# A change to a kernel

A Trainium2 kernel in raw Bass. Each change is traced through the code before it is run; then its result is given, and at the end why.

## The inputs

From the reference program:

~~~python
kernel_name = 'mk_metaformer_d1_conv_nhwc256_r4_10b186'
~~~

The reference program's inputs, by name, type and shape:

~~~text
x: float32 [32, 16, 16, 64]
L0_conv_w_q: float32 [1, 1, 64, 256]
L0_conv_w_k: float32 [1, 1, 64, 256]
L0_conv_w_v: float32 [1, 1, 64, 256]
L0_conv_w_local: float32 [3, 3, 256, 256]
L0_conv_b_local: float32 [256]
L0_conv_w_out: float32 [1, 1, 256, 64]
L0_conv_b_out: float32 [64]
L0_ffn_Wg: float32 [64, 8]
L0_ffn_bg: float32 [8]
L0_ffn_W1: float32 [8, 64, 256]
L0_ffn_b1: float32 [8, 256]
L0_ffn_W2: float32 [8, 256, 64]
L0_ffn_b2: float32 [8, 64]
~~~

## The kernel

This version passes the check below. Parts that the changes do not touch are left out, as marked.

~~~python
import numpy as np
import concourse.bass as bass
from concourse import mybir
from contextlib import ExitStack
F32 = mybir.dt.float32
F16 = mybir.dt.float16
U32 = mybir.dt.uint32
ACT = mybir.ActivationFunctionType
ALU = mybir.AluOpType
AX = mybir.AxisListType
B, HI, WI, C = 32, 16, 16, 64
HEADS, DK, WSZ = 8, 32, 8
HC = HEADS * DK
E, HID = 8, 256
P = 128
WT = WSZ * WSZ
NT = B * HI * WI // P
TG = 4
NG = NT // TG
GT = TG * P
IG = GT // (HI * WI)
PAIRS = HEADS // 2
EP = E // 2
TAPS = 9
PADW = WI + 2
CH = E * HID // P
EPS_C, EPS_T = 1e-6, 1e-5
SCALE = DK ** -0.5
XS = 16.0
WS = 16.0
def at(g, per, extra):
    i, off = g
    static = off * per + extra
    return static if i is None else i * (2 * per) + static
def sh(g, d):
    return (g[0], g[1] + d)
def real(g):
    return g[0] is not None or 0 <= g[1] < NG
def is_step(g, s):
    return g[0] is None and g[1] == s
def tile(g, u):
    return sh(g, u // TG), u % TG
def idx(g, per, extra=0):
    return at(g, per, extra)
def wait(eng, sem, value):
    if isinstance(value, int) and value <= 0:
        return
    eng.wait_ge(sem, value)
def steps(eng, body, first, last):
    for s in range(first, 4):
        body((None, s))
    with eng.Fori(2, NG // 2 - 1) as i:
        body((i, 0))
        body((i, 1))
    for s in range(NG - 2, last + 1):
        body((None, s))
def expert(c):
    return 2 * (c // 4) + c % 2, (c % 4) // 2
N2 = NT - 4 * TG
TP = (TAPS + 1) // 2
QT = NT // 4
GATE = 21
def program(nc, x, w_q, w_k, w_v, w_local, b_local, w_out, b_out, wg, bg, w1, b1, w2, b2, out):
    ctx = ExitStack()
    with ctx:
        def sb(name, shape, dt=F32):
            return ctx.enter_context(nc.sbuf_tensor(name, shape, dt))
        def sem(name):
            return ctx.enter_context(nc.semaphore(name))
        ident = sb("ident", [P, P])
# ... lines 71 to 76 left out
        wqT = sb("wqT", [DK, HEADS, 2, C])
        wkT = sb("wkT", [DK, HEADS, C])
        wvTh = sb("wvTh", [DK, HEADS, C])
        wvT = sb("wvT", [P, 2, C])
        wloc = sb("wloc", [P, 2, TAPS, HC])
        wo_sb = sb("wo_sb", [P, 2, C])
        wo_h = sb("wo_h", [DK, HEADS, C])
        vl = sb("vl", [P, TP, HC])
        vlT = sb("vlT", [P, TP, 2, P])
        rows = sb("rows", [23, P])
        cols = sb("cols", [P, 23])
        ybias = sb("ybias", [P, 1])
# ... lines 89 to 92 left out
        cv32 = sb("cv32", [C, TAPS * C])
        cv = sb("cv", [P, TAPS, 2, C], F16)
# ... lines 95 to 143 left out
        banks = [ctx.enter_context(nc.psum_tensor(f"bank{i}", [P, 512], F32)) for i in range(8)]
        wqkv_in = sem("wqkv_in")
        wout_in = sem("wout_in")
        wlocs = sem("wlocs")
        rows_in = sem("rows_in")
# ... lines 149 to 151 left out
        wT_done = sem("wT_done")
        qk_ready = sem("qk_ready")
        v_ready = sem("v_ready")
        g_done = sem("g_done")
        g_ready = sem("g_ready")
        wvo_done = sem("wvo_done")
        wvo_ready = sem("wvo_ready")
        vl_done = sem("vl_done")
        vl_ready = sem("vl_ready")
        cols_done = sem("cols_done")
        cols_ready = sem("cols_ready")
        vlT_done = sem("vlT_done")
        vlT_ready = sem("vlT_ready")
        cw_done = sem("cw_done")
        cw_ready = sem("cw_ready")
        ybias_ready = sem("ybias_ready")
        cv_ready = sem("cv_ready")
        cv_in = sem("cv_in")
        gatew_ready = sem("gatew_ready")
        dself = sem("dself")
# ... lines 172 to 225 left out
        out_tiles = out.rearrange("(t p) d -> p t d", p=P)
        dots = [banks[0], banks[1]]
        ptb, zb = banks[2], banks[3]
        attb = banks[4]
        BTA, BTB, X16, XT32, A0, A1, YT, A2, A3 = range(9)
        turn = [banks[5 + k % 3] for k in range(9)]
        a_turn = (A0, A1, A2, A3)
        hidb = [banks[i] for i in range(4)]
        outb = [banks[4], banks[5]]
        ring = [banks[6], banks[7]]
        vltb = [banks[0], banks[2], banks[3]]
        def w1_part(u):
            return slice(u * E * HID // 4, (u + 1) * E * HID // 4)
        def half(bank):
            return bank[:, 0:256].bitcast(F16)
        @block.sync
        def _(sp):
            sp.dma_start(wq_sb[:], w_q[0, 0]).then_inc(wqkv_in, 16)
            sp.dma_start(wk_sb[:], w_k[0, 0]).then_inc(wqkv_in, 16)
            sp.dma_start(wv_sb[:], w_v[0, 0]).then_inc(wqkv_in, 16)
            sp.dma_start(x_sb[:, 0:QT, :], x_tiles[:, 0:QT, :]).then_inc(xl[0], 16)
            for k in range(2):
                sp.dma_start(wloc[:, k], w_local.rearrange("a b i o -> i (a b) o")[k * P:(k + 1) * P]).then_inc(wlocs, 16)
            sp.dma_start(rows[0:16, :], b1.rearrange("e (k n) -> (e k) n", n=P)).then_inc(rows_in, 16)
            sp.dma_start(rows[16:20, :], b2.rearrange("(p e) n -> p (e n)", e=2)).then_inc(rows_in, 16)
            sp.dma_start(rows[20:22, :], b_local.rearrange("(k n) -> k n", n=P)).then_inc(rows_in, 16)
            for k in range(2):
                sp.dma_start(rows[22:23, k * C:(k + 1) * C], b_out.unsqueeze(0)).then_inc(rows_in, 16)
            for q in range(1, 4):
                sp.dma_start(x_sb[:, q * QT:(q + 1) * QT, :], x_tiles[:, q * QT:(q + 1) * QT, :]).then_inc(xl[q], 16)
            sp.dma_start(bg_sb[:], bg.unsqueeze(0).broadcast_to([P, E])).then_inc(ffnw, 16)
            for h in range(2):
                sp.dma_start(wg_sb[h * C:(h + 1) * C, :], wg).then_inc(ffnw, 16)
            for h in range(2):
                sp.dma_start(w1_sb[h * C:(h + 1) * C, :].rearrange("c (e n) -> c e n", e=E),
                             w1.rearrange("e c n -> c e n")).then_inc(ffnw, 16)
            sp.dma_start(w2_sb[:], w2.rearrange("e (k n) c -> n e k c", n=P)).then_inc(ffnw, 16)
            sp.wait_ge(cv_ready, 2)
            sp.dma_start(cv[C:P], cv[0:C]).then_inc(cv_in, 16)
            def body(g):
                prv = sh(g, -1)
                if real(prv):
                    b = prv[1] % 2
                    wait(sp, out_ready, at(prv, 1, 1))
                    sp.dma_start(out_tiles[:, bass.ds(idx(prv, TG), TG), :], ob[:, b]).then_inc(stored[b], 16)
            steps(sp, body, 0, NG)
            for b in range(2):
                sp.wait_ge(stored[b], 16 * (NG // 2))
        @block.gpsimd
        def _(pool):
            nc.gpsimd.memset(ident[:], 0.0).then_inc(pself, 1)
            nc.gpsimd.iota(iota8[:], [[1, E]], base=0, channel_multiplier=0,
                           allow_small_or_imprecise_dtypes=True).then_inc(idn, 1)
# ... lines 279 to 281 left out
            pool.wait_ge(idn, 2)
            nc.gpsimd.tensor_copy(ident16[:], ident[:]).then_inc(idn, 1)
            nc.gpsimd.memset(xsp[:], 0.0).then_inc(zeroed, 1)
            nc.gpsimd.memset(bd[:], 0.0).then_inc(zeroed, 1)
            def body(g):
                for u in range(TG):
                    t, v = tile(g, u)
                    if not real(t):
                        continue
                    wait(pool, rs_ready, at(t, TG, v + 1))
                    wait(pool, pt_done, at(t, TG, v - 1))
                    nc.gpsimd.tensor_tensor(pn[:, v % 2, :].rearrange("p (h j) -> p h j", h=HEADS), pe_[:, v % 2],
                                            rs[:, v % 2].unsqueeze(2).broadcast_to([P, HEADS, WT]),
                                            ALU.mult).then_inc(pn_ready, 1)
            steps(pool, body, 0, NG - 1)
            def experts(g):
                if not real(g):
                    return
                b = g[1] % 2
                wait(pool, f_done, at(g, 1, -1))
                wait(pool, yw_ready, at(g, EP, 2))
                nc.gpsimd.tensor_tensor(acc[:, b], yw[:, 0], yw[:, 1], ALU.add).then_inc(acc_ready, 1)
                for p in (2, 3):
                    wait(pool, yw_ready, at(g, EP, p + 1))
                    wait(pool, acc_ready, at(g, 3, p - 1))
                    nc.gpsimd.tensor_tensor(acc[:, b], acc[:, b], yw[:, p], ALU.add).then_inc(acc_ready, 1)
            steps(pool, experts, 0, NG - 1)
        @block.scalar
        def _(act):
            act.dma_start(wo_h[:], w_out[0, 0].rearrange("(h d) o -> d h o", d=DK)).then_inc(wout_in, 16)
            act.dma_start(wo_sb[:], w_out[0, 0].rearrange("(k i) o -> i k o", i=P)).then_inc(wout_in, 16)
            act.wait_ge(wT_done, 1)
            nc.scalar.copy(wkT[:], banks[1][0:DK, :].rearrange("p (h c) -> p h c", h=HEADS)).then_inc(qk_ready, 1)
            act.wait_ge(wT_done, 2)
            nc.scalar.copy(wvTh[:], banks[2][0:DK, :].rearrange("p (h c) -> p h c", h=HEADS)).then_inc(v_ready, 1)
            nc.scalar.copy(wvT[:], banks[3][:, 0:2 * C].rearrange("p (k c) -> p k c", k=2)).then_inc(v_ready, 1)
            act.wait_ge(sq_in, 1)
            nc.scalar.sqrt(vb[:, 0:QT], va[:, 0:QT]).then_inc(sq_done, 1)
            def gate_tanh(t):
                wait(act, gate_step, at(t, GATE, 7))
                nc.scalar.activation(th[:, t[1] % 2], gap[:, t[1] % 2], ACT.Tanh, scale=0.5).then_inc(tanh_ready, 1)
            def weights_out(t):
                wait(act, wt_done, at(t, 1, 1))
                wait(act, wb_done, at(t, EP, -EP))
                nc.scalar.copy(wdT[:, t[1] % 2], half(ring[1])[0:2 * E]).then_inc(wt_ready, 1)
            def spread_out(t, p):
                wait(act, wb_done, at(t, EP, p + 1))
                wait(act, yw_ready, at(t, EP, -EP))
                nc.scalar.copy(wb[:, t[1] % 2, p], ring[p % 2][:]).then_inc(wb_ready, 1)
            first = (None, 0)
            def body(g):
                nxt = sh(g, 1)
                if is_step(g, 0):
                    for j in range(2):
                        act.wait_ge(vl_done, j + 1)
                        nc.scalar.copy(vl[:, 2 * j:2 * j + 2], banks[2 + j][:].rearrange("p (m o) -> p m o", m=2)).then_inc(vl_ready, 1)
                    act.wait_ge(vl_done, 3)
                    nc.scalar.copy(vl[0:C, TP - 1], banks[4][0:C, 0:HC]).then_inc(vl_ready, 1)
                    for j in range(2):
                        act.wait_ge(vlT_done, j + 1)
                        nc.scalar.copy(vlT[:, 2 * j:2 * j + 2], vltb[j][:].rearrange("p (m a c) -> p m a c", m=2, a=2)).then_inc(vlT_ready, 1)
                    act.wait_ge(vlT_done, 3)
                    nc.scalar.copy(vlT[:, TP - 1, :, 0:C], vltb[2][:, 0:2 * C].rearrange("p (a c) -> p a c", a=2)).then_inc(vlT_ready, 1)
                    act.wait_ge(cw_done, 1)
                    nc.scalar.mul(cv32[:, 0:8 * C], banks[4][0:C, :], WS).then_inc(cw_ready, 1)
                    act.wait_ge(cw_done, 2)
                    nc.scalar.mul(cv32[:, 8 * C:], banks[3][0:C, 0:C], WS).then_inc(cw_ready, 1)
                for u in range(TG):
                    if real(nxt):
                        if u == 1:
                            wait(act, x16_done, at(nxt, 1, 1))
                            wait(act, conv_done, at(nxt, 1, -1))
                            if is_step(nxt, 0):
                                act.wait_ge(zeroed, 1)
                            b = nxt[1] % 2
                            src = half(turn[X16])
                            nc.scalar.copy(xsp[:, b, :, 1:1 + HI, 1:1 + WI],
                                           src.rearrange("p (m y c) -> p m y c", m=IG, y=HI)).then_inc(xsp_ready, 1)
                        if u in (2, 3):
                            for pr in (2 * (u - 2), 2 * (u - 2) + 1):
# ... lines 362 to 364 left out
                                dst = aa[:, nxt[1] % 2, pr, :].rearrange("p (n ty c) -> p ty n c", n=2, c=WSZ)
                                nc.scalar.mul(dst, src[:].rearrange("p (ty n c) -> p ty n c", n=2, c=WSZ),
                                              1.0 / WS).then_inc(a_ready, 1)
                    t, v = tile(g, u)
                    if real(t):
                        wait(act, sub_ready, at(t, TG, v + 1))
                        wait(act, pn_ready, at(t, TG, v - 1))
                        wait(act, sum_ready, at(t, TG, v - 1))
                        nc.scalar.activation(pe_[:, v % 2], sc[:, v % 2], ACT.Exp,
                                             scale=SCALE / XS / XS).then_inc(exp_ready, 1)
                    t, v = tile(g, u - 2)
                    if real(t):
                        wait(act, pt_done, at(t, TG, v + 1))
                        wait(act, z_done, at(t, TG, v - 1))
                        nc.scalar.copy(pt[:, v % 2], ptb[:].rearrange("p (a b) -> p a b", a=PAIRS)).then_inc(pt_ready, 1)
                    t, v = tile(g, u - 3)
                    if real(t):
                        wait(act, z_done, at(t, TG, v + 1))
                        wait(act, att_done, at(t, 1, -1))
                        nc.scalar.copy(zs[:, t[1] % 2, v], zb[:].rearrange("p (a b) -> p a b", a=PAIRS)).then_inc(z_ready, 1)
                    if is_step(g, NG) and u == 0:
                        gate_tanh(first)
                    if is_step(g, NG) and u == 2:
                        weights_out(first)
                    if is_step(g, 2) and u == 1:
                        act.wait_ge(sq_in, 2)
                        nc.scalar.sqrt(vb[:, QT:], va[:, QT:]).then_inc(sq_done, 1)
                    if is_step(g, NG - 2) and u == 1:
                        act.wait_ge(sq_in, 3)
                        nc.scalar.sqrt(vb[:, 0:N2], va[:, 0:N2]).then_inc(sq_done, 1)
                    if is_step(g, 3):
                        act.wait_ge(ffnw, 16 * 6)
                        nc.scalar.mul(w1_hi[:, w1_part(u)], w1_sb[:, w1_part(u)], WS).then_inc(w1_high, 1)
                    prv = sh(g, -1)
                    if u == TG - 1 and real(prv):
                        wait(act, att_done, at(prv, 1, 1))
                        wait(act, yt_done, at(prv, 1, -1))
                        nc.scalar.activation(ys[:, prv[1] % 2, :], attb[:], ACT.Identity, scale=1.0 / (XS * WS), bias=ybias[:, 0:1]).then_inc(y_ready, 1)
                    if is_step(g, NG) and u in (2, 3):
                        spread_out(first, 2 * (u - 2))
                        spread_out(first, 2 * (u - 2) + 1)
            steps(act, body, -1, NG)
            def experts(g):
# ... lines 408 to 411 left out
                for j in range(CH // 2):
                    if real(g):
                        for c in (2 * j, 2 * j + 1):
# ... lines 415 to 417 left out
                            nc.scalar.activation(hh[:, c % 4], hidb[c % 4][:], ACT.Gelu, scale=1.0 / (XS * WS),
                                                 bias=cols[:, 2 * e + k:2 * e + k + 1]).then_inc(gelu_ready, 1)
                    if j == 3 and real(nxt):
                        gate_tanh(nxt)
# ... lines 422 to 428 left out
        def _(dve):
            n = [0]
            def link(ins):
                n[0] += 1
                ins.then_inc(dself, 1)
                dve.wait_ge(dself, n[0])
            def variance(eps, lo, hi):
                me, qe, mo, qo = (st[:, lo:hi, k] for k in (1, 2, 4, 5))
                m, a, b_, v = (t[:, lo:hi] for t in (mean, va, vb, vc))
                link(nc.vector.tensor_tensor(m, me, mo, ALU.add))
                link(nc.vector.tensor_tensor(a, me, mo, ALU.subtract))
                link(nc.vector.tensor_tensor(b_, qe, qo, ALU.add))
                link(nc.vector.tensor_scalar(m, m, 0.5, None, ALU.mult))
                link(nc.vector.tensor_tensor(a, a, a, ALU.mult))
                link(nc.vector.tensor_scalar(b_, b_, 1.0 / C, eps, ALU.mult, ALU.add))
                link(nc.vector.scalar_tensor_tensor(v, a, 0.25, b_, ALU.mult, ALU.add))
                nc.vector.tensor_copy(a, v).then_inc(sq_in, 1)
            def rsqrt(count, lo, hi):
                r, a, b_, v = (t[:, lo:hi] for t in (rstd, va, vb, vc))
                dve.wait_ge(sq_done, count)
                link(nc.vector.reciprocal(r, b_))
                link(nc.vector.tensor_tensor(b_, r, r, ALU.mult))
                link(nc.vector.tensor_tensor(a, b_, v, ALU.mult))
                link(nc.vector.tensor_scalar(a, a, -0.5 * XS, 1.5 * XS, ALU.mult, ALU.add))
                link(nc.vector.tensor_tensor(r, r, a, ALU.mult))
            def statistics(lo, hi):
                dve.wait_ge(xl[lo // QT], 16)
                for v in range(lo, hi):
                    nc.vector.bn_stats(st[:, v, :], x_sb[:, v, :]).then_inc(st1_ready, 1)
            def split_g():
                dve.wait_ge(g_done, 1)
                link(nc.vector.tensor_scalar(g32[:], banks[4][:], WS, None, ALU.mult))
                link(nc.vector.tensor_copy(g_hi[:], g32[:]))
                nc.vector.tensor_tensor(g_lo[:], g32[:], g_hi[:], ALU.subtract).then_inc(g_ready, 1)
            dve.wait_ge(wT_done, 1)
            nc.vector.tensor_copy(wqT[:], banks[0][0:DK, :].rearrange("p (h c) -> p h c", h=HEADS)
                                  .unsqueeze(2).broadcast_to([DK, HEADS, 2, C])).then_inc(qk_ready, 1)
            statistics(0, QT)
            dve.wait_ge(st1_ready, QT)
            variance(EPS_C, 0, QT)
            rsqrt(1, 0, QT)
            def normalise(g, src, dup, hb):
                b = g[1] % 2
                for v in range(TG):
                    o = xn[:, b, v] if dup else xn[:, b, v, 0]
                    i = src[:, idx(g, TG, v), :]
                    if dup:
                        i = i.unsqueeze(1).broadcast_to([P, 2, C])
                    ins = nc.vector.tensor_scalar(o, i, mean[:, bass.ds(idx(g, TG, v), 1)],
                                                  rstd[:, bass.ds(idx(g, TG, v), 1)], ALU.subtract, ALU.mult)
# ... lines 479 to 482 left out
                nc.vector.tensor_tensor(hl[:, b, :, 1, :], xn[:, b, :, 0, :], hl[:, b, :, 0, :],
                                        ALU.subtract).then_inc(norm_ready, 1)
            def gate(t, residual_high=None):
                b = t[1] % 2
                done = [0]
                def step(ins):
                    done[0] += 1
                    ins.then_inc(gate_step, 1)
                def after():
                    wait(dve, gate_step, at(t, GATE, done[0]))
# ... lines 493 to 528 left out
            def second_xs(t):
                wait(dve, xt2_done, at(t, 1, 1))
                wait(dve, h_done, at(t, CH, -CH))
                nc.vector.tensor_copy(xs2[:, t[1] % 2], half(ring[0])).then_inc(xs2_ready, 1)
            first, second = (None, 0), (None, 1)
            def body(g):
                nxt, prv2, nn = sh(g, 1), sh(g, -2), sh(g, 2)
                if is_step(g, -1):
                    split_g()
                    dve.wait_ge(wvo_done, 1)
                    nc.vector.tensor_scalar(wvo[:], banks[0][:, 0:PAIRS * C].rearrange("p (a c) -> p a c", a=PAIRS),
                                            WS, None, ALU.mult).then_inc(wvo_ready, 1)
                if is_step(g, 0):
                    dve.wait_ge(cols_done, 1)
                    nc.vector.tensor_copy(cols[:], banks[1][:, 0:23]).then_inc(cols_ready, 1)
                    link(nc.vector.memset(ybias[:], 0.0))
                    dve.wait_ge(cw_done, 2)
                    dve.wait_ge(cols_ready, 1)
                    nc.vector.tensor_tensor(ybias[0:C, :], banks[1][0:C, 256:257], cols[0:C, 22:23], ALU.add).then_inc(ybias_ready, 1)
                    dve.wait_ge(cw_ready, 2)
                    cvt = cv32[:].rearrange("p (t c) -> p t c", t=TAPS)
                    nc.vector.tensor_copy(cv[0:C, :, 0, :], cvt).then_inc(cv_ready, 1)
                    dve.wait_ge(cv_ready, 1)
                    nc.vector.tensor_tensor(cv[0:C, :, 1, :], cvt, cv[0:C, :, 0, :], ALU.subtract).then_inc(cv_ready, 1)
                if is_step(g, 3):
                    dve.wait_ge(ffnw, 16 * 6)
                    link(nc.vector.tensor_scalar(wg_sb[:], wg_sb[:], WS, None, ALU.mult))
                    link(nc.vector.tensor_copy(wg_hl[:, 0], wg_sb[:]))
                    nc.vector.tensor_tensor(wg_hl[:, 1], wg_sb[:], wg_hl[:, 0], ALU.subtract).then_inc(gatew_ready, 1)
                    dve.wait_ge(idn, 3)
                    nc.vector.tensor_tensor(
                        sel[:].rearrange("k p (e c) -> k (p e) c", e=2),
                        ident[0:2 * E, 0:E].unsqueeze(2).broadcast_to([2 * E, E, C]),
                        ident[0:2 * E, E:2 * E].unsqueeze(2).broadcast_to([2 * E, E, C]), ALU.add).then_inc(gatew_ready, 1)
                for u in range(TG):
                    t, v = tile(g, u)
                    if real(t):
# ... lines 566 to 570 left out
                        nc.vector.tensor_tensor(sc[:, v % 2], src, mx[:, v % 2].unsqueeze(2).broadcast_to([P, HEADS, WT]),
                                                ALU.subtract).then_inc(sub_ready, 1)
                    t, v = tile(g, u - 1)
                    if real(t):
# ... lines 575 to 589 left out
                    if u == 2 and real(prv2):
# ... lines 591 to 594 left out
                        xd = x1[:, bass.ds(idx(prv2, TG), TG), :]
                        nc.vector.tensor_tensor(tmp[:, b], src[:, :, 0], xs, ALU.add).then_inc(x1_ready, 1)
                        wait(dve, x1_ready, at(prv2, 2, 1))
                        nc.vector.tensor_tensor(xd, src[:, :, 1], tmp[:, b], ALU.add).then_inc(x1_ready, 1)
                        wait(dve, x1_ready, at(prv2, 2, 2))
                        for v in range(TG):
                            ins = nc.vector.bn_stats(st[:, idx(prv2, TG, v), :], x1[:, idx(prv2, TG, v), :])
                        ins.then_inc(st_ready, 1)
                    if u == 0 and real(g):
                        for k in range(2):
                            wait(dve, bt_done, at(g, 2, k + 1))
                            wait(dve, z_done, at(g, TG, -TG))
                            nc.vector.tensor_copy(bt[:, g[1] % 2, k * TG:(k + 1) * TG],
                                                  turn[BTA + k][:].rearrange("p (a b) -> p a b", a=TG)).then_inc(bt_ready, 1)
                    if is_step(g, 3):
                        dve.wait_ge(w1_high, u + 1)
                        nc.vector.scalar_tensor_tensor(w1_lo[:, w1_part(u)], w1_sb[:, w1_part(u)], WS, w1_hi[:, w1_part(u)],
                                                       ALU.mult, ALU.subtract).then_inc(w1_ready, 1)
                    if is_step(g, 0) and u > 0:
                        statistics(QT + (u - 1) * QT // 2, QT + u * QT // 2)
                    if is_step(g, 1) and u < 3:
                        statistics(QT + (u + 3) * QT // 2, QT + (u + 4) * QT // 2)
                    if is_step(g, 2) and u == 0:
                        dve.wait_ge(st1_ready, NT)
                        variance(EPS_C, QT, NT)
                    if is_step(g, 2) and u == 2:
                        rsqrt(2, QT, NT)
                    if is_step(g, NG - 2) and u == 0:
                        dve.wait_ge(st_ready, N2 // TG)
# ... lines 624 to 639 left out
            def experts(g):
# ... lines 641 to 644 left out
                def pair_out(t, p):
                    wait(dve, ffn2_done, at(t, CH // 2, 2 * p + 2))
                    wait(dve, wb_ready, at(t, EP, p + 1))
                    wait(dve, acc_ready, at(t, 3, (-2, -2, -1, 0)[p]))
                    nc.vector.scalar_tensor_tensor(yw[:, p], outb[p % 2][:], cols[:, 16 + p:17 + p], wb[:, t[1] % 2, p],
                                                   ALU.add, ALU.mult).then_inc(yw_ready, 1)
                halves = ring[0][:].rearrange("p (t k c) -> p t k c", t=TG, k=2)
                def residual_high():
                    wait(dve, f_done, at(prv, 1, 1))
                    nc.vector.tensor_tensor(tmp[:, prv[1] % 2], halves[:, :, 0], x1[:, bass.ds(idx(prv, TG), TG), :],
                                            ALU.add).then_inc(o_step, 1)
                for j in range(CH // 2):
                    if j == 0:
# ... lines 658 to 665 left out
                    if j == 3:
# ... lines 667 to 670 left out
                        if real(prv):
                            b = prv[1] % 2
                            wait(dve, stored[b], at(sh(prv, -b), 8, 0))
                            wait(dve, o_step, at(prv, 1, 1))
                            nc.vector.tensor_tensor(ob[:, b], halves[:, :, 1], tmp[:, b], ALU.add).then_inc(out_ready, 1)
                    if j == 7 and real(nn):
                        wait(dve, xt2_done, at(nn, 1, -1))
# ... lines 678 to 680 left out
        def _(pe):
# ... lines 682 to 690 left out
            last.then_inc(wT_done, 1)
            pe.wait_ge(qk_ready, 2)
            for h in range(HEADS):
                last = nc.tensor.matmul(banks[4][:, h * C:(h + 1) * C], wqT[:, h].rearrange("p a c -> p (a c)"), wkT[:, h],
                                        start=True, stop=True)
            last.then_inc(g_done, 1)
            pe.wait_ge(v_ready, 2)
            pe.wait_ge(idn, 3)
            pe.wait_ge(wout_in, 32)
            for h in range(HEADS):
                o = (h % 2) * C
                last = nc.tensor.matmul(banks[0][o:o + C, (h // 2) * C:(h // 2 + 1) * C], wvTh[:, h], wo_h[:, h],
                                        start=True, stop=True)
            last.then_inc(wvo_done, 1)
            def conv_weights():
                pe.wait_ge(wlocs, 32)
                for j in range(2):
                    for hf in range(2):
                        for ic in range(2):
                            last = nc.tensor.matmul(banks[2 + j][hf * C:(hf + 1) * C, :], wvT[:, ic],
                                                    wloc[:, ic, 4 * j + hf:4 * j + hf + 3:2, :], start=(ic == 0), stop=(ic == 1))
                    last.then_inc(vl_done, 1)
                pe.wait_ge(g_ready, 1)
                for ic in range(2):
                    last = nc.tensor.matmul(banks[4][0:C, 0:HC], wvT[:, ic], wloc[:, ic, TAPS - 1], start=(ic == 0), stop=(ic == 1))
                last.then_inc(vl_done, 1)
                pe.wait_ge(rows_in, 16 * 5)
                nc.tensor.transpose(banks[1][:, 0:23], rows[:], ident[0:23, 0:23]).then_inc(cols_done, 1)
                pe.wait_ge(wvo_ready, 1)
                for m in range(TP):
                    pe.wait_ge(vl_ready, m // 2 + 1)
                    if m == 2:
                        pe.wait_ge(vl_ready, 3)
                    n = P if m < TP - 1 else C
                    for k in range(2):
                        o = (m % 2) * 2 * P + k * n
                        last = nc.tensor.transpose(vltb[m // 2][:, o:o + n], vl[0:n, m, k * P:(k + 1) * P], ident[0:n, 0:n])
                    if m % 2 == 1 or m == TP - 1:
                        last.then_inc(vlT_done, 1)
                pe.wait_ge(cols_ready, 1)
                for k in range(2):
                    nc.tensor.matmul(banks[1][0:C, 256:257], wo_sb[:, k], cols[:, 20 + k:21 + k], start=(k == 0), stop=(k == 1))
                for k in range(TAPS):
                    pe.wait_ge(vlT_ready, k // 4 + 1)
                    for oc in range(2):
                        last = nc.tensor.matmul(banks[4 if k < 8 else 3][0:C, (k % 8) * C:(k % 8 + 1) * C],
                                                vlT[:, k // 2, oc, (k % 2) * C:(k % 2 + 1) * C], wo_sb[:, oc],
                                                start=(oc == 0), stop=(oc == 1))
                    if k >= 7:
                        last.then_inc(cw_done, 1)
                pe.wait_ge(cw_ready, 2)
                pe.wait_ge(ybias_ready, 1)
            def do_a(nxt, pr):
                b = nxt[1] % 2
                bank = turn[a_turn[pr]]
                rhs = xsp[:, b, :, 1:1 + HI, 1:1 + WI]
                for hv, wsp in enumerate((g_hi, g_lo)):
                    last = nc.tensor.matmul(bank[:], wsp[:, pr * P:(pr + 1) * P], rhs, start=(hv == 0), stop=(hv == 1))
                last.then_inc(a_done, 1)
            def second_xt(t):
                wait(pe, norm_ready, at(t, 1, NG + 1))
                wait(pe, wb_ready, at(t, EP, -1))
                for k in range(TG):
                    last = nc.tensor.transpose(half(ring[0])[:, k * P:(k + 1) * P],
                                               hl[:, t[1] % 2, k].rearrange("p a c -> p (a c)"), ident16[:])
                last.then_inc(xt2_done, 1)
            def gate_logits(t):
                wait(pe, xs2_ready, at(t, 1, 1))
                wait(pe, wb_ready, at(t, EP, 0))
                for v in range(TG):
                    last = nc.tensor.matmul(ring[1][:, v * 2 * E:(v + 1) * 2 * E], xs2[:, t[1] % 2, v * P:(v + 1) * P],
                                            wg_hl[:].rearrange("p k e -> p (k e)"), start=True, stop=True)
                last.then_inc(gate_done, 1)
            def weights_t(t):
                wait(pe, gate_step, at(t, GATE, GATE))
                for k in range(TG):
                    last = nc.tensor.transpose(half(ring[1])[0:2 * E, k * P:(k + 1) * P],
                                               wdh[:, t[1] % 2, k].rearrange("p a e -> p (a e)"), ident16[:])
                last.then_inc(wt_done, 1)
            def spread(t, p):
                wait(pe, wt_ready, at(t, 1, 1))
                if p == 0:
                    wait(pe, out_ready, at(sh(t, -2), 1, 1))
                wait(pe, wb_ready, at(t, EP, p - 1))
                nc.tensor.matmul(ring[p % 2][:], sel[:, p], wdT[:, t[1] % 2], start=True, stop=True).then_inc(wb_done, 1)
            first = (None, 0)
            def body(g):
                nxt, prv, prv2 = sh(g, 1), sh(g, -1), sh(g, -2)
                if is_step(g, 0):
                    conv_weights()
                for u in range(TG):
                    t, v = tile(g, u)
                    if real(t):
                        b = t[1] % 2
                        if v == 0:
                            wait(pe, a_ready, at(t, PAIRS, PAIRS))
                            wait(pe, bd_ready, at(t, 2, 2))
                        wait(pe, sub_ready, at(t, TG, v - 1))
                        for pr in range(PAIRS):
                            for w in range(2):
                                last = nc.tensor.matmul(
                                    dots[v % 2][w * WT:(w + 1) * WT, pr * P:(pr + 1) * P],
                                    aa[:, b, pr, w * TG * WT + v * WT:w * TG * WT + (v + 1) * WT],
                                    bd[:, b, 2 * v + w].rearrange("p a j -> p (a j)"), start=True, stop=True)
                        last.then_inc(dots_done, 1)
# ... lines 796 to 828 left out
                    if u == 2:
                        if real(nxt):
                            if is_step(nxt, 0):
                                pe.wait_ge(g_ready, 1)
                            wait(pe, xsp_ready, at(nxt, 1, 1))
                            wait(pe, bt_ready, at(nxt, 2, 0))
# ... lines 835 to 854 left out
                    if u == 3:
# ... lines 856 to 860 left out
                        if real(prv):
                            wait(pe, z_ready, at(prv, TG, TG))
                            for k in range(2):
                                for hf in range(2):
                                    pr = 2 * hf + k
                                    last = nc.tensor.matmul(attb[hf * C:(hf + 1) * C, :], wvo[:, pr], zs[:, prv[1] % 2, :, pr, :],
                                                            start=False, stop=(k == 1), skip_group_check=True)
                            last.then_inc(att_done, 1)
                    t, v = tile(g, u - 2)
                    if real(t):
                        wait(pe, pn_ready, at(t, TG, v + 1))
                        wait(pe, pt_ready, at(t, TG, v))
                        for pr in range(PAIRS):
                            last = nc.tensor.transpose(ptb[:, pr * P:(pr + 1) * P], pn[:, v % 2, pr * P:(pr + 1) * P], ident[:])
                        last.then_inc(pt_done, 1)
                    t, v = tile(g, u - 3)
# ... lines 877 to 892 left out
                def ffn2(t, j):
                    for c in (2 * j, 2 * j + 1):
                        e, k = expert(c)
                        hf = (e % 2) * C
                        wait(pe, gelu_ready, at(t, CH, c + 1))
                        if k == 0 and c % 2 == 0:
                            wait(pe, yw_ready, at(t, EP, c // 4 - 1))
                        last = nc.tensor.matmul(outb[(c // 4) % 2][hf:hf + C, :], w2_sb[:, e, k], hh[:, c % 4],
                                                start=(k == 0), stop=(k == 1))
                    last.then_inc(ffn2_done, 1)
# ... lines 903 to 935 left out
_INS = ['x', 'L0_conv_w_q', 'L0_conv_w_k', 'L0_conv_w_v', 'L0_conv_w_local', 'L0_conv_b_local', 'L0_conv_w_out',
        'L0_conv_b_out', 'L0_ffn_Wg', 'L0_ffn_bg', 'L0_ffn_W1', 'L0_ffn_b1', 'L0_ffn_W2', 'L0_ffn_b2']
def kernel(**inputs):
# ... lines 939 to 942 left out
    for name in _INS:
# ... lines 944 to 947 left out
        args.append(nc.dram_tensor(f"in_{name}", a.shape, mybir.dt.from_np(a.dtype), kind="ExternalInput").ap())
    args.append(nc.dram_tensor("out", (B * HI * WI, C), F32, kind="ExternalOutput").ap())
# ... lines 950 to 953 left out
~~~

## The check

Each version is built for the chip and then run in the instruction-level simulator with its race detector on. The run must end, and the outputs must be finite and agree with the reference within bounds. A version can fail by a data race, a semaphore race, a deadlock, NaN or inf, wrong values, a read of memory that it has not written, or a refusal by the build. The simulator fills memory that was never written with NaN and refuses most reads of bytes that still belong to an earlier tile.

## Change 1, to the kernel above

~~~diff
--- before.py
+++ after.py
@@ -162,6 +162,7 @@
         cols_ready = sem("cols_ready")
         vlT_done = sem("vlT_done")
         vlT_ready = sem("vlT_ready")
+        ybias_done = sem("ybias_done")
         cw_done = sem("cw_done")
         cw_ready = sem("cw_ready")
         ybias_ready = sem("ybias_ready")
@@ -233,7 +234,8 @@
         hidb = [banks[i] for i in range(4)]
         outb = [banks[4], banks[5]]
         ring = [banks[6], banks[7]]
-        vltb = [banks[0], banks[2], banks[3]]
+        vlb = [banks[4], banks[3], banks[4]]
+        vltb = [banks[3], banks[4], banks[3]]
         def w1_part(u):
             return slice(u * E * HID // 4, (u + 1) * E * HID // 4)
         def half(bank):
@@ -244,13 +246,13 @@
             sp.dma_start(wk_sb[:], w_k[0, 0]).then_inc(wqkv_in, 16)
             sp.dma_start(wv_sb[:], w_v[0, 0]).then_inc(wqkv_in, 16)
             sp.dma_start(x_sb[:, 0:QT, :], x_tiles[:, 0:QT, :]).then_inc(xl[0], 16)
-            for k in range(2):
-                sp.dma_start(wloc[:, k], w_local.rearrange("a b i o -> i (a b) o")[k * P:(k + 1) * P]).then_inc(wlocs, 16)
             sp.dma_start(rows[0:16, :], b1.rearrange("e (k n) -> (e k) n", n=P)).then_inc(rows_in, 16)
             sp.dma_start(rows[16:20, :], b2.rearrange("(p e) n -> p (e n)", e=2)).then_inc(rows_in, 16)
             sp.dma_start(rows[20:22, :], b_local.rearrange("(k n) -> k n", n=P)).then_inc(rows_in, 16)
             for k in range(2):
                 sp.dma_start(rows[22:23, k * C:(k + 1) * C], b_out.unsqueeze(0)).then_inc(rows_in, 16)
+            for k in range(2):
+                sp.dma_start(wloc[:, k], w_local.rearrange("a b i o -> i (a b) o")[k * P:(k + 1) * P]).then_inc(wlocs, 16)
             for q in range(1, 4):
                 sp.dma_start(x_sb[:, q * QT:(q + 1) * QT, :], x_tiles[:, q * QT:(q + 1) * QT, :]).then_inc(xl[q], 16)
             sp.dma_start(bg_sb[:], bg.unsqueeze(0).broadcast_to([P, E])).then_inc(ffnw, 16)
@@ -311,7 +313,8 @@
             act.dma_start(wo_h[:], w_out[0, 0].rearrange("(h d) o -> d h o", d=DK)).then_inc(wout_in, 16)
             act.dma_start(wo_sb[:], w_out[0, 0].rearrange("(k i) o -> i k o", i=P)).then_inc(wout_in, 16)
             act.wait_ge(wT_done, 1)
-            nc.scalar.copy(wkT[:], banks[1][0:DK, :].rearrange("p (h c) -> p h c", h=HEADS)).then_inc(qk_ready, 1)
+            nc.scalar.copy(wqT[:], banks[0][0:DK, :].rearrange("p (h c) -> p h c", h=HEADS)
+                           .unsqueeze(2).broadcast_to([DK, HEADS, 2, C])).then_inc(qk_ready, 1)
             act.wait_ge(wT_done, 2)
             nc.scalar.copy(wvTh[:], banks[2][0:DK, :].rearrange("p (h c) -> p h c", h=HEADS)).then_inc(v_ready, 1)
             nc.scalar.copy(wvT[:], banks[3][:, 0:2 * C].rearrange("p (k c) -> p k c", k=2)).then_inc(v_ready, 1)
@@ -329,23 +332,28 @@
                 wait(act, yw_ready, at(t, EP, -EP))
                 nc.scalar.copy(wb[:, t[1] % 2, p], ring[p % 2][:]).then_inc(wb_ready, 1)
             first = (None, 0)
+            def conv_weights_out(u):
+                if u == 0:
+                    for j in range(2):
+                        act.wait_ge(vl_done, j + 1)
+                        nc.scalar.copy(vl[:, 2 * j:2 * j + 2], vlb[j][:].rearrange("p (m o) -> p m o", m=2)).then_inc(vl_ready, 1)
+                if u == 1:
+                    act.wait_ge(vl_done, 3)
+                    nc.scalar.copy(vl[0:C, TP - 1], vlb[2][0:C, 0:HC]).then_inc(vl_ready, 1)
+                for j in range(2):
+                    if u == j + 1:
+                        act.wait_ge(vlT_done, j + 1)
+                        nc.scalar.copy(vlT[:, 2 * j:2 * j + 2], vltb[j][:].rearrange("p (m a c) -> p m a c", m=2, a=2)).then_inc(vlT_ready, 1)
+                if u == 2:
+                    act.wait_ge(vlT_done, 3)
+                    nc.scalar.copy(vlT[:, TP - 1, :, 0:C], vltb[2][:, 0:2 * C].rearrange("p (a c) -> p a c", a=2)).then_inc(vlT_ready, 1)
+                if u == 3:
+                    act.wait_ge(cw_done, 1)
+                    nc.scalar.mul(cv32[:, 8 * C:], banks[3][0:C, 0:C], WS).then_inc(cw_ready, 1)
+                    act.wait_ge(cw_done, 2)
+                    nc.scalar.mul(cv32[:, 0:8 * C], banks[4][0:C, :], WS).then_inc(cw_ready, 1)
             def body(g):
                 nxt = sh(g, 1)
-                if is_step(g, 0):
-                    for j in range(2):
-                        act.wait_ge(vl_done, j + 1)
-                        nc.scalar.copy(vl[:, 2 * j:2 * j + 2], banks[2 + j][:].rearrange("p (m o) -> p m o", m=2)).then_inc(vl_ready, 1)
-                    act.wait_ge(vl_done, 3)
-                    nc.scalar.copy(vl[0:C, TP - 1], banks[4][0:C, 0:HC]).then_inc(vl_ready, 1)
-                    for j in range(2):
-                        act.wait_ge(vlT_done, j + 1)
-                        nc.scalar.copy(vlT[:, 2 * j:2 * j + 2], vltb[j][:].rearrange("p (m a c) -> p m a c", m=2, a=2)).then_inc(vlT_ready, 1)
-                    act.wait_ge(vlT_done, 3)
-                    nc.scalar.copy(vlT[:, TP - 1, :, 0:C], vltb[2][:, 0:2 * C].rearrange("p (a c) -> p a c", a=2)).then_inc(vlT_ready, 1)
-                    act.wait_ge(cw_done, 1)
-                    nc.scalar.mul(cv32[:, 0:8 * C], banks[4][0:C, :], WS).then_inc(cw_ready, 1)
-                    act.wait_ge(cw_done, 2)
-                    nc.scalar.mul(cv32[:, 8 * C:], banks[3][0:C, 0:C], WS).then_inc(cw_ready, 1)
                 for u in range(TG):
                     if real(nxt):
                         if u == 1:
@@ -386,6 +394,8 @@
                         gate_tanh(first)
                     if is_step(g, NG) and u == 2:
                         weights_out(first)
+                    if is_step(g, 0):
+                        conv_weights_out(u)
                     if is_step(g, 2) and u == 1:
                         act.wait_ge(sq_in, 2)
                         nc.scalar.sqrt(vb[:, QT:], va[:, QT:]).then_inc(sq_done, 1)
@@ -461,8 +471,7 @@
                 link(nc.vector.tensor_copy(g_hi[:], g32[:]))
                 nc.vector.tensor_tensor(g_lo[:], g32[:], g_hi[:], ALU.subtract).then_inc(g_ready, 1)
             dve.wait_ge(wT_done, 1)
-            nc.vector.tensor_copy(wqT[:], banks[0][0:DK, :].rearrange("p (h c) -> p h c", h=HEADS)
-                                  .unsqueeze(2).broadcast_to([DK, HEADS, 2, C])).then_inc(qk_ready, 1)
+            nc.vector.tensor_copy(wkT[:], banks[1][0:DK, :].rearrange("p (h c) -> p h c", h=HEADS)).then_inc(qk_ready, 1)
             statistics(0, QT)
             dve.wait_ge(st1_ready, QT)
             variance(EPS_C, 0, QT)
@@ -538,18 +547,6 @@
                     dve.wait_ge(wvo_done, 1)
                     nc.vector.tensor_scalar(wvo[:], banks[0][:, 0:PAIRS * C].rearrange("p (a c) -> p a c", a=PAIRS),
                                             WS, None, ALU.mult).then_inc(wvo_ready, 1)
-                if is_step(g, 0):
-                    dve.wait_ge(cols_done, 1)
-                    nc.vector.tensor_copy(cols[:], banks[1][:, 0:23]).then_inc(cols_ready, 1)
-                    link(nc.vector.memset(ybias[:], 0.0))
-                    dve.wait_ge(cw_done, 2)
-                    dve.wait_ge(cols_ready, 1)
-                    nc.vector.tensor_tensor(ybias[0:C, :], banks[1][0:C, 256:257], cols[0:C, 22:23], ALU.add).then_inc(ybias_ready, 1)
-                    dve.wait_ge(cw_ready, 2)
-                    cvt = cv32[:].rearrange("p (t c) -> p t c", t=TAPS)
-                    nc.vector.tensor_copy(cv[0:C, :, 0, :], cvt).then_inc(cv_ready, 1)
-                    dve.wait_ge(cv_ready, 1)
-                    nc.vector.tensor_tensor(cv[0:C, :, 1, :], cvt, cv[0:C, :, 0, :], ALU.subtract).then_inc(cv_ready, 1)
                 if is_step(g, 3):
                     dve.wait_ge(ffnw, 16 * 6)
                     link(nc.vector.tensor_scalar(wg_sb[:], wg_sb[:], WS, None, ALU.mult))
@@ -606,14 +603,28 @@
                             wait(dve, z_done, at(g, TG, -TG))
                             nc.vector.tensor_copy(bt[:, g[1] % 2, k * TG:(k + 1) * TG],
                                                   turn[BTA + k][:].rearrange("p (a b) -> p a b", a=TG)).then_inc(bt_ready, 1)
+                    if is_step(g, -1) and u == 3:
+                        dve.wait_ge(cols_done, 1)
+                        nc.vector.tensor_copy(cols[:], banks[1][:, 0:23]).then_inc(cols_ready, 1)
+                    if is_step(g, 0) and u == 0:
+                        link(nc.vector.memset(ybias[:], 0.0))
+                        dve.wait_ge(ybias_done, 1)
+                        dve.wait_ge(cols_ready, 1)
+                        nc.vector.tensor_tensor(ybias[0:C, :], banks[1][0:C, 256:257], cols[0:C, 22:23], ALU.add).then_inc(ybias_ready, 1)
+                    if is_step(g, 1) and u == 0:
+                        dve.wait_ge(cw_ready, 2)
+                        cvt = cv32[:].rearrange("p (t c) -> p t c", t=TAPS)
+                        nc.vector.tensor_copy(cv[0:C, :, 0, :], cvt).then_inc(cv_ready, 1)
+                        dve.wait_ge(cv_ready, 1)
+                        nc.vector.tensor_tensor(cv[0:C, :, 1, :], cvt, cv[0:C, :, 0, :], ALU.subtract).then_inc(cv_ready, 1)
                     if is_step(g, 3):
                         dve.wait_ge(w1_high, u + 1)
                         nc.vector.scalar_tensor_tensor(w1_lo[:, w1_part(u)], w1_sb[:, w1_part(u)], WS, w1_hi[:, w1_part(u)],
                                                        ALU.mult, ALU.subtract).then_inc(w1_ready, 1)
                     if is_step(g, 0) and u > 0:
                         statistics(QT + (u - 1) * QT // 2, QT + u * QT // 2)
-                    if is_step(g, 1) and u < 3:
-                        statistics(QT + (u + 3) * QT // 2, QT + (u + 4) * QT // 2)
+                    if is_step(g, 1) and u > 0:
+                        statistics(QT + (u + 2) * QT // 2, QT + (u + 3) * QT // 2)
                     if is_step(g, 2) and u == 0:
                         dve.wait_ge(st1_ready, NT)
                         variance(EPS_C, QT, NT)
@@ -702,44 +713,41 @@
                 last = nc.tensor.matmul(banks[0][o:o + C, (h // 2) * C:(h // 2 + 1) * C], wvTh[:, h], wo_h[:, h],
                                         start=True, stop=True)
             last.then_inc(wvo_done, 1)
-            def conv_weights():
-                pe.wait_ge(wlocs, 32)
-                for j in range(2):
-                    for hf in range(2):
-                        for ic in range(2):
-                            last = nc.tensor.matmul(banks[2 + j][hf * C:(hf + 1) * C, :], wvT[:, ic],
-                                                    wloc[:, ic, 4 * j + hf:4 * j + hf + 3:2, :], start=(ic == 0), stop=(ic == 1))
+            def conv_weights(u):
+                if u == 0:
+                    pe.wait_ge(wlocs, 32)
+                    for j in range(2):
+                        for hf in range(2):
+                            for ic in range(2):
+                                last = nc.tensor.matmul(vlb[j][hf * C:(hf + 1) * C, :], wvT[:, ic],
+                                                        wloc[:, ic, 4 * j + hf:4 * j + hf + 3:2, :], start=(ic == 0), stop=(ic == 1))
+                        last.then_inc(vl_done, 1)
+                if u == 1:
+                    pe.wait_ge(vl_ready, 1)
+                    for ic in range(2):
+                        last = nc.tensor.matmul(vlb[2][0:C, 0:HC], wvT[:, ic], wloc[:, ic, TAPS - 1], start=(ic == 0), stop=(ic == 1))
                     last.then_inc(vl_done, 1)
-                pe.wait_ge(g_ready, 1)
-                for ic in range(2):
-                    last = nc.tensor.matmul(banks[4][0:C, 0:HC], wvT[:, ic], wloc[:, ic, TAPS - 1], start=(ic == 0), stop=(ic == 1))
-                last.then_inc(vl_done, 1)
-                pe.wait_ge(rows_in, 16 * 5)
-                nc.tensor.transpose(banks[1][:, 0:23], rows[:], ident[0:23, 0:23]).then_inc(cols_done, 1)
-                pe.wait_ge(wvo_ready, 1)
-                for m in range(TP):
-                    pe.wait_ge(vl_ready, m // 2 + 1)
-                    if m == 2:
-                        pe.wait_ge(vl_ready, 3)
-                    n = P if m < TP - 1 else C
-                    for k in range(2):
-                        o = (m % 2) * 2 * P + k * n
-                        last = nc.tensor.transpose(vltb[m // 2][:, o:o + n], vl[0:n, m, k * P:(k + 1) * P], ident[0:n, 0:n])
-                    if m % 2 == 1 or m == TP - 1:
+                for j in range(3):
+                    if (j == 0 and u == 1) or (j > 0 and u == 2):
+                        pe.wait_ge(vl_ready, min(j + 2, 3))
+                        if j == 2:
+                            pe.wait_ge(vlT_ready, 1)
+                        for m in range(2 * j, min(2 * j + 2, TP)):
+                            n = P if m < TP - 1 else C
+                            for k in range(2):
+                                o = (m % 2) * 2 * P + k * n
+                                last = nc.tensor.transpose(vltb[j][:, o:o + n], vl[0:n, m, k * P:(k + 1) * P], ident[0:n, 0:n])
                         last.then_inc(vlT_done, 1)
-                pe.wait_ge(cols_ready, 1)
-                for k in range(2):
-                    nc.tensor.matmul(banks[1][0:C, 256:257], wo_sb[:, k], cols[:, 20 + k:21 + k], start=(k == 0), stop=(k == 1))
-                for k in range(TAPS):
-                    pe.wait_ge(vlT_ready, k // 4 + 1)
-                    for oc in range(2):
-                        last = nc.tensor.matmul(banks[4 if k < 8 else 3][0:C, (k % 8) * C:(k % 8 + 1) * C],
-                                                vlT[:, k // 2, oc, (k % 2) * C:(k % 2 + 1) * C], wo_sb[:, oc],
-                                                start=(oc == 0), stop=(oc == 1))
-                    if k >= 7:
-                        last.then_inc(cw_done, 1)
-                pe.wait_ge(cw_ready, 2)
-                pe.wait_ge(ybias_ready, 1)
+                if u == 3:
+                    pe.wait_ge(vlT_ready, 3)
+                    for k in [TAPS - 1] + list(range(TAPS - 1)):
+                        for oc in range(2):
+                            last = nc.tensor.matmul(banks[4 if k < 8 else 3][0:C, (k % 8) * C:(k % 8 + 1) * C],
+                                                    vlT[:, k // 2, oc, (k % 2) * C:(k % 2 + 1) * C], wo_sb[:, oc],
+                                                    start=(oc == 0), stop=(oc == 1))
+                        if k >= 7:
+                            last.then_inc(cw_done, 1)
+                    pe.wait_ge(cw_ready, 1)
             def do_a(nxt, pr):
                 b = nxt[1] % 2
                 bank = turn[a_turn[pr]]
@@ -776,8 +784,6 @@
             first = (None, 0)
             def body(g):
                 nxt, prv, prv2 = sh(g, 1), sh(g, -1), sh(g, -2)
-                if is_step(g, 0):
-                    conv_weights()
                 for u in range(TG):
                     t, v = tile(g, u)
                     if real(t):
@@ -786,6 +792,8 @@
                             wait(pe, a_ready, at(t, PAIRS, PAIRS))
                             wait(pe, bd_ready, at(t, 2, 2))
                         wait(pe, sub_ready, at(t, TG, v - 1))
+                        if is_step(t, 0) and v == 1:
+                            pe.wait_ge(ybias_ready, 1)
                         for pr in range(PAIRS):
                             for w in range(2):
                                 last = nc.tensor.matmul(
@@ -866,6 +874,17 @@
                                     last = nc.tensor.matmul(attb[hf * C:(hf + 1) * C, :], wvo[:, pr], zs[:, prv[1] % 2, :, pr, :],
                                                             start=False, stop=(k == 1), skip_group_check=True)
                             last.then_inc(att_done, 1)
+                    if is_step(g, -1) and u == 3:
+                        pe.wait_ge(rows_in, 16 * 5)
+                        nc.tensor.transpose(banks[1][:, 0:23], rows[:], ident[0:23, 0:23]).then_inc(cols_done, 1)
+                    if is_step(g, 0):
+                        if u == 0:
+                            pe.wait_ge(cols_ready, 1)
+                            for k in range(2):
+                                last = nc.tensor.matmul(banks[1][0:C, 256:257], wo_sb[:, k], cols[:, 20 + k:21 + k],
+                                                        start=(k == 0), stop=(k == 1))
+                            last.then_inc(ybias_done, 1)
+                        conv_weights(u)
                     t, v = tile(g, u - 2)
                     if real(t):
                         wait(pe, pn_ready, at(t, TG, v + 1))
~~~

### Trace

1. The diff, hunk by hunk.
- New semaphore `ybias_done`.
- `vlb` = banks 4, 3, 4. `vltb` = banks 3, 4, 3 (was 0, 2, 3).
- SP: the `wloc` loads move behind the `rows` loads.
- ACT copies `wqT` from bank 0. DVE copies `wkT` from bank 1. The engines are swapped.
- ACT: the block at the head of step 0 becomes `conv_weights_out(u)`, called late in each `u` of step 0. The order of the two `cw_done` reads is reversed.
- DVE: the `cols` copy moves to step -1, u=3; `ybias` to step 0, u=0; `cv` to step 1, u=0. The `statistics` calls of step 1 shift to u=1..3.
- PE: `conv_weights(u)` is spread over step 0. The waits on `g_ready`, `wvo_ready` and `cw_ready` 2 leave it, and a new wait on `cw_ready` 1 stands at u=3. The wait on `ybias_ready` moves before the dots of tile 1. The `cols` transpose moves to step -1, u=3.

2. Swapped copies. ACT waits `wT_done` 1 and reads bank 0; DVE waits the same and reads bank 1. Each increments `qk_ready` once, and PE waits `qk_ready` 2 before reading `wqT` and `wkT`. The broadcast source covers [DK, HEADS, 2, C], the shape of `wqT`. Both engines may read PSUM. Closed by `pe.wait_ge(qk_ready, 2)`.

3. DMA order. `rows_in` still totals 80 and `wlocs` 32, each with a full wait. Each wait asks for the complete count of its own semaphore, so moving the starts changes nothing but time.

4. Statistics. Step 1 used u=0,1,2 with offsets u+3; now u=1,2,3 with u+2. With QT=16, u=1 gives 40 to 48 and u=3 gives 56 to 64. The same ranges result, before `st1_ready` NT in step 2.

5. Does PE overwrite bank 4 while DVE still reads G? `conv_weights(0)` has no `g_ready` wait of its own. In step -1, u=2, `if is_step(nxt, 0): pe.wait_ge(g_ready, 1)` runs earlier on PE, and the `g32` read is linked before the increment. That line closes it.

6. Is bank 0 free for the dots of tile 0 without `wvo_ready`? The `wvo` read stands at the head of DVE's step -1. The dots wait for `bd_ready`, whose increment is in left-out lines. No printed ACT or Pool line increments it, and the values come late in step -1. This looks ordered through DVE's queue, but the printed lines do not settle it completely.

7. Bank 1. The `cols` transpose follows `qk_ready` 2. DVE waits `cols_done` and copies, and PE waits `cols_ready` before the `ybias` matmuls. DVE waits `ybias_done`, adds, and increments `ybias_ready`. PE waits for that at tile 1 before writing `dots[1]`, which is bank 1. Access order is sound. Whether DVE's preceding `bt_done` wait is met by PE's u=0 is in left-out lines.

8. `conv_weights`, u=0. PE fills bank 4 (j=0) and bank 3 (j=1), raising `vl_done` to 2. ACT at u=0 first waits `sub_ready` 1 for its exp, then reaches `conv_weights_out(0)`, copies both banks and raises `vl_ready` to 2. PE's dots of tile 0 come before its block, so the subtraction can proceed.

9. u=1. PE waits `ybias_ready`, issues the dots of tile 1, then waits `vl_ready` 1 and refills bank 4, making `vl_done` 3. With j=0 it waits `vl_ready` 2, so bank 3 is drained, and transposes m=0,1 into it, making `vlT_done` 1. ACT copies `vl[0:C, TP - 1]`, making `vl_ready` 3, and then bank 3, making `vlT_ready` 1.

10. u=2. PE waits `vl_ready` 3 and writes m=2,3 into bank 4. It waits `vlT_ready` 1 and writes m=4 into bank 3, making `vlT_done` 3. PE then continues to `tile(g, 0)` and makes `pt_done` 1. ACT at u=2 stands, before it reaches `conv_weights_out(2)`, at `wait(act, pt_done, at(t, TG, v + 1))`, which is 1. PE's block at u=2 needs only increments from ACT's u=1, so this passes. ACT then copies both banks, making `vlT_ready` 3.

11. u=3, the same question with the numbers. PE's block sits before `t, v = tile(g, u - 2)`. It waits `vlT_ready` 3, which is met. It issues k=8 into bank 3 (`cw_done` 1), then k=0..7 into bank 4 (`cw_done` 2). Then it executes `pe.wait_ge(cw_ready, 1)`. Who raises `cw_ready`? Only the two `nc.scalar.mul(cv32...)` lines in `conv_weights_out(3)`.

12. Where is ACT? Within u=3 the order is: a-copies for `nxt`, exp of tile 3, then `tile(g, u - 2)` with g=(None,0), giving v=1. That tile is real, and the wait is `pt_done` >= `at((None,0), 4, 2)` = 2. Next, `tile(g, 0)` waits `z_done` >= 1. Only then, past the `is_step(g, NG)` tests, comes `if is_step(g, 0): conv_weights_out(u)`.

13. Can `pt_done` be 2 by then? PE raises it once per tile after four transposes, in the block after `conv_weights(u)`. Step -1 has no real tile for u-2, and step 0 with u=0,1 gives group -1, not real. So u=2 makes it 1, and the second increment needs PE to pass `cw_ready` 1 at u=3. ACT needs `pt_done` 2 before it can raise `cw_ready`. PE waits for ACT and ACT waits for PE. The same holds for `z_done` 1, since PE's tile u-3 work also lies behind that wait.

14. Is there a way out? ACT runs its stream in order, and the multiply sits behind the blocked wait in the same stream. In the old code ACT's whole block stood at the head of step 0, before any `pt_done` or `z_done` wait. The left-out PE lines between the two printed places cannot release ACT, because the transposes that raise `pt_done` are printed. The cycle is on every schedule.

15. Later places, briefly. `cv` is made in step 1, u=0 after `cw_ready` 2, and SP waits `cv_ready` 2. The reuse of bank 4 as `attb` would rest on `cv_in` in left-out lines. None of this is reached: DVE stalls too once it needs tiles beyond those finished.

16. Weighing. The bank handoffs among 3 and 4 are each guarded by the right count. The removed `wvo_ready` wait is only a possible worry and appears covered. The circular wait at step 0, u=3 between `cw_ready` 1 on PE and `pt_done` 2 on ACT is certain. The forecast is a deadlock in step 0, before any output is stored.

Verdict before the run: it deadlocks (chance of passing: 3 in 100).

### Result

The version deadlocked.

~~~text
DeadlockException: Deadlock detected!
simulate(): machine quiescent with 10 timeline(s) still parked — deadlock:
  Core 0: ACT waits for PE, PE waits for ACT.
  The program has branches, so an instruction said to be still to come may never run.
  Core 0: ACT is stuck at I-412 (TensorCopy, kernel.py:387): pt_done (Sem153) is 1 and must be >= 2. PE I-3519 (Matmult, kernel.py:893) would add 1, but comes 4 instructions after I-3515, where PE is stuck; 30 more instructions would add to it.
  Core 0: PE is stuck at I-3515 (EventSemaphore, just before kernel.py:893): cw_ready (Sem125) is 0 and must be >= 1. ACT I-416 (Activation, kernel.py:352) would add 1, but comes 2 instructions after I-412, where ACT is stuck; 1 more instruction would add to it.
  Core 0: SP is stuck at I-73 (DMACopy, kernel.py:266): cv_ready (Sem127) is 0 and must be >= 2. DVE I-1699 (TensorCopy, kernel.py:617) would add 1, but comes 8 instructions after I-1685, where DVE is stuck; 1 more instruction would add to it.
  Core 0: PL is stuck at I-135 (EventSemaphore, just before kernel.py:295): rs_ready (Sem151) is 3 and must be >= 4. DVE I-1693 (Reciprocal, kernel.py:576) would add 1, but comes 5 instructions aft
~~~

## Trying a fix

Steps 11 to 13 found it: ACT I-412 needs `pt_done` 2, PE I-3515 needs `cw_ready` 1. `conv_weights_out(u)` must precede ACT's `pt_done` and `z_done` waits, as PE's block does; delaying only PE's wait would leave the `z_done` cycle. The message's last line is cut.

~~~diff
--- before.py
+++ after.py
@@ -381,4 +381,6 @@
                         nc.scalar.activation(pe_[:, v % 2], sc[:, v % 2], ACT.Exp,
                                              scale=SCALE / XS / XS).then_inc(exp_ready, 1)
+                    if is_step(g, 0):
+                        conv_weights_out(u)
                     t, v = tile(g, u - 2)
                     if real(t):
@@ -395,6 +397,4 @@
                     if is_step(g, NG) and u == 2:
                         weights_out(first)
-                    if is_step(g, 0):
-                        conv_weights_out(u)
                     if is_step(g, 2) and u == 1:
                         act.wait_ge(sq_in, 2)
~~~

At u=3 ACT now needs only `cw_done` 1 and 2, which PE raises before its `cw_ready` wait. At u=2 `vlT_done` 3 needs only ACT's work from u=1. No count changes, and bank 3 is still drained before PE's z work. The risk is a fault hidden in step 1: bank 4 reuse likely rests on a left-out `cv_in` wait, and `wvo` on DVE order. Both look likely to hold. Chance of passing: 88 in 100.

The patched version passed the check.

The pass confirms that step 0 runs through and later reuse brings no reported fault; the patched version was not run on a chip. It cures the cycle and drops no wait. ACT's `pt` and `zs` copies at u=2 and u=3 now queue behind the weight copies. "would leave the `z_done` cycle" holds only for a wait kept before PE's z work, whose place is in left-out lines, as are any wait on `cv_in` and the increment of `bd_ready`.

## Why change 1 failed

The deciding rule comes from the code and the message: when each of two engines stands at a wait whose missing increments all lie behind the other's wait, neither can pass. Before the change, the head of step 0 protected these lines: ACT's whole block and PE's `conv_weights()` both stood there, ahead of the waits on `pt_done` and `z_done`. The Trainium skill's page on debugging hangs lists an unsatisfiable set of semaphore waits as a cause, so a chip would hang too (not run).

The trace in hindsight. The forecast of a deadlock in step 0 was right, and steps 11 to 13 decided it.

Step 6 rested on left-out lines: no printed line increments `bd_ready`, so that its values come late in step -1 was a guess. The patched version also has no PE wait on `wvo_ready` in `conv_weights`, and it passed. Step 15's `cv_in` remark rested on left-out lines too.

The failing run settles step 7's doubt about progress: `rs_ready` is 3 and PE has reached u=3, beyond its `ybias_ready` wait.

To carry over. When a block of producer and consumer work is spread over the turns of a loop on two engines, compare its place among the existing waits on both engines, turn by turn. Here PE's block at u=1 and u=2 waited only for ACT's block of an earlier turn; u=3 was the first turn in which it waited for ACT's block of the same turn, and that closed the cycle.
